# Re-layout of the small mixing stage: frequency pairs across partitions and even/odd kinds across PSUM banks, with reassigned banks, second mixing and shrink layouts

A Trainium2 kernel in raw Bass, reviewed for correctness before it was run.

## The reference

~~~python
import numpy as np
import jax
import jax.numpy as jnp
def _softmax(x, axis=-1):
    return jax.nn.softmax(x, axis=axis)
def _gelu(x):
    return jax.nn.gelu(x, approximate=True)
def _silu(x):
    return jax.nn.silu(x)
def _sigmoid(x):
    return jax.nn.sigmoid(x)
def _layernorm(x, axis=-1, eps=1e-5):
    m = jnp.mean(x, axis=axis, keepdims=True)
    v = jnp.var(x, axis=axis, keepdims=True)
    return (x - m) / jnp.sqrt(v + eps)
def _scatter_add(tgt, idx, src, axis=0):
    return tgt.at[idx].add(src)
def _segment_sum(src, seg, n):
    return jax.ops.segment_sum(src, seg, n)
kernel_name = 'mk_conv_seq_d1_conv_nhwc768_a81cee'
def setup_inputs(seed: int = 0):
    np.random.seed(seed)
    _w = jnp.asarray
    def _rec_inputs():
        import jax
        import jax.numpy as jnp
        _gk = jax.random.key(seed)
        x = -4.65e-05 + 0.9999 * jax.random.normal(jax.random.fold_in(_gk, 1), (4, 128, 128, 768), jnp.float32)
        return x
    x = _rec_inputs()
    def _L0_conv_setup():
        import jax, jax.numpy as jnp
        import numpy as np
        B, H, W, C = (4, 128, 128, 768)
        NUM_BLOCKS = 8
        BLOCK = C // NUM_BLOCKS
        HSF = 1
        SCALE = 0.02
        LAMBD = 0.01
        HARD_FRAC = 1.0
        def softshrink(v, lambd):
            return jnp.where(v > lambd, v - lambd, jnp.where(v < -lambd, v + lambd, 0.0))
        key = jax.random.key(seed)
        ks = jax.random.split(key, 5)
        return {'x': jax.random.normal(ks[0], (B, H, W, C), dtype=jnp.float32), 'w1': SCALE * jax.random.normal(ks[1], (2, NUM_BLOCKS, BLOCK, BLOCK * HSF), dtype=jnp.float32), 'b1': SCALE * jax.random.normal(ks[2], (2, NUM_BLOCKS, BLOCK * HSF), dtype=jnp.float32), 'w2': SCALE * jax.random.normal(ks[3], (2, NUM_BLOCKS, BLOCK * HSF, BLOCK), dtype=jnp.float32), 'b2': SCALE * jax.random.normal(ks[4], (2, NUM_BLOCKS, BLOCK), dtype=jnp.float32)}
    _L0_conv_all = _L0_conv_setup()
    _L0_conv_in = {k: v for k, v in _L0_conv_all.items() if k in ('w1', 'b1', 'w2', 'b2', )}
    del _L0_conv_all
    return {
        "x": x,
        "L0_conv_w1": _L0_conv_in["w1"],
        "L0_conv_b1": _L0_conv_in["b1"],
        "L0_conv_w2": _L0_conv_in["w2"],
        "L0_conv_b2": _L0_conv_in["b2"],
    }
def reference(x, L0_conv_w1, L0_conv_b1, L0_conv_w2, L0_conv_b2):
    import jax
    import jax.numpy as jnp
    def _L0_conv_ref(x, w1, b1, w2, b2):
        import jax, jax.numpy as jnp
        import numpy as np
        B, H, W, C = (4, 128, 128, 768)
        NUM_BLOCKS = 8
        BLOCK = C // NUM_BLOCKS
        HSF = 1
        SCALE = 0.02
        LAMBD = 0.01
        HARD_FRAC = 1.0
        def softshrink(v, lambd):
            return jnp.where(v > lambd, v - lambd, jnp.where(v < -lambd, v + lambd, 0.0))
        bias = x
        dtype = x.dtype
        xf = jnp.fft.rfft2(x.astype(jnp.float32), axes=(1, 2), norm='ortho')
        b, h, wf, c = xf.shape
        xf = xf.reshape(b, h, wf, NUM_BLOCKS, BLOCK)
        total_modes = H * W // 2 + 1
        kept = min(int(total_modes * HARD_FRAC), wf)
        xr = jnp.real(xf[:, :, :kept])
        xi = jnp.imag(xf[:, :, :kept])
        o1r = jax.nn.relu(jnp.einsum('bhwni,nio->bhwno', xr, w1[0]) - jnp.einsum('bhwni,nio->bhwno', xi, w1[1]) + b1[0])
        o1i = jax.nn.relu(jnp.einsum('bhwni,nio->bhwno', xi, w1[0]) + jnp.einsum('bhwni,nio->bhwno', xr, w1[1]) + b1[1])
        o2r = jnp.einsum('bhwno,noi->bhwni', o1r, w2[0]) - jnp.einsum('bhwno,noi->bhwni', o1i, w2[1]) + b2[0]
        o2i = jnp.einsum('bhwno,noi->bhwni', o1i, w2[0]) + jnp.einsum('bhwno,noi->bhwni', o1r, w2[1]) + b2[1]
        o2r = softshrink(o2r, LAMBD)
        o2i = softshrink(o2i, LAMBD)
        if kept < wf:
            pad = [(0, 0), (0, 0), (0, wf - kept), (0, 0), (0, 0)]
            o2r = jnp.pad(o2r, pad)
            o2i = jnp.pad(o2i, pad)
        xc = (o2r + 1j * o2i).reshape(b, h, wf, c)
        out = jnp.fft.irfft2(xc, s=(H, W), axes=(1, 2), norm='ortho').astype(dtype)
        return out + bias
    def _gn(v, G=32, eps=1e-5):
        B_, H_, W_, C_ = v.shape
        g = v.reshape(B_, H_, W_, G, C_ // G)
        m = jnp.mean(g, axis=(1, 2, 4), keepdims=True)
        s = jnp.var(g, axis=(1, 2, 4), keepdims=True)
        return ((g - m) / jnp.sqrt(s + eps)).reshape(v.shape)
    def _ln_c(v, eps=1e-6):
        m = jnp.mean(v, axis=-1, keepdims=True)
        s = jnp.var(v, axis=-1, keepdims=True)
        return (v - m) / jnp.sqrt(s + eps)
    def _ln_t(v, eps=1e-5):
        m = jnp.mean(v, axis=-1, keepdims=True)
        s = jnp.var(v, axis=-1, keepdims=True)
        return (v - m) / jnp.sqrt(s + eps)
    def _to_tokens(v):
        B_, H_, W_, C_ = v.shape
        return v.reshape(B_, H_ * W_, C_)
    def _from_tokens(t, like):
        return t.reshape(like.shape)
    x = _L0_conv_ref(x, L0_conv_w1, L0_conv_b1, L0_conv_w2, L0_conv_b2)
    return x
_drawn_inputs = setup_inputs
def setup_inputs(seed=0):
    import zlib
    import numpy as np
    out = dict(_drawn_inputs(seed))
    spreads = {}
    factors = {'L0_conv_b1': 8.0}
    for name, (base, spread) in spreads.items():
        noise = np.random.default_rng([zlib.crc32(name.encode()), seed]).standard_normal(out[name].shape)
        drawn = base * np.exp(spread * noise) if base else spread * noise
        out[name] = jnp.asarray(drawn.astype(out[name].dtype))
    for name, factor in factors.items():
        out[name] = (out[name] * factor).astype(out[name].dtype)
    return out
~~~

## The kernel before

This version passed the check below.

~~~python
from contextlib import ExitStack
import concourse.bass as bass
from concourse import mybir
ACT = mybir.ActivationFunctionType
ALU = mybir.AluOpType
F32 = mybir.dt.float32
F32R = mybir.dt.float32r
B, H, W, C = 4, 128, 128, 768
NB = 8
CB = C // NB
LAMBD = 0.01
HC = H // 2 + 1
HS = H // 2 - 1
HALF = 64
KW = W // 2 + 1
PAIRS = 2
STEPS = B * NB // PAIRS
BIG = 128
SMALL = 2 * CB - BIG
CUT = BIG - CB
CG = 4
LINE_SIZES = [CG] * 22 + [3, 2, 2, 1]
LINE_GROUPS = [(sum(LINE_SIZES[:i]), n) for i, n in enumerate(LINE_SIZES)]
NG = len(LINE_GROUPS)
assert sum(LINE_SIZES) == CB and NG % 2 == 0
RING_A = 6
RING_H = 6
def packer_a(g):
    return "act" if g < RING_A + 2 or g % 3 == 2 else "dve"
def packer_h(g):
    return "act" if g < RING_H or g % 3 == 2 else "dve"
def mover(stage, g):
    if stage == 0 and g < 4:
        return "act"
    return "dve" if g % 2 else "act"
def upto(owner, g, who):
    return sum(owner(i) == who for i in range(g + 1))
PACKED_A = {who: upto(packer_a, NG - 1, who) for who in ("act", "dve")}
PACKED_H = {who: upto(packer_h, NG - 1, who) for who in ("act", "dve")}
MOVED = {who: [upto(lambda g, s=s: mover(s, g), NG - 1, who) for s in (0, 1)] for who in ("act", "dve")}
GROUP_PAIRS = ([[(6, 7), (8, 9)], [(0, 64), (62, 63)]]
               + [[(k, k + 1), (k + 2, k + 3)] for k in range(10, 62, 4)]
               + [[(2, 3), (4, 5)], [(1, None)]])
NU = len(GROUP_PAIRS)
EDGES = 1
LATE = 12
FOLD_ROWS = 10
FOLDS = -(-HALF // FOLD_ROWS)
FOLD_AT = 4
PACK_AT = FOLD_AT + FOLDS
HG = 5
NF = HC // HG
STORE_AFTER = (1, 3, 5, 7, 9, 11, 12)
LOADS = 4
STORES = 2 * len(STORE_AFTER)
COLS = {}
_at = 0
for _name, _n in (("fwd_w", W), ("fwd_w_odd", W), ("fwd_h", H), ("inv_h", H), ("inv_w_even", W), ("inv_w_odd", W),
                  ("merge_even", H), ("merge_odd", H)):
    COLS[_name] = (_at, _at + _n)
    _at += _n
TABLE = _at
FWD = 2 * W
MIX = {}
_at = 0
for _name, _n in (("w1_big", 2 * CB), ("w2_big", 2 * CB), ("w1_small_big", BIG), ("w2_small", 2 * CB),
                  ("w1_small_small", 2 * SMALL), ("b1", 2), ("b2", 2 * CB)):
    MIX[_name] = (_at, _at + _n)
    _at += _n
MIXED = _at
def transform_table():
    import numpy as np
    def cos(a, b):
        k = np.outer(a, b) % 128
        v = np.cos(2 * np.pi * k / 128)
        v[(k == 32) | (k == 96)] = 0.0
        return v
    def sin(a, b):
        return cos(a, b) * 0 + np.where(np.outer(a, b) % 64 == 0, 0.0, np.sin(2 * np.pi * (np.outer(a, b) % 128) / 128))
    n = np.arange(128)
    kw = np.arange(1, 64)
    kh = np.concatenate([np.arange(0, 65), -np.arange(1, 64)])
    fwd_w = np.zeros((128, 128))
    fwd_w[:, 0] = 1.0
    fwd_w[:, 1] = 1.0 - 2.0 * (n % 2)
    fwd_w[:, 2::2] = cos(n, kw)
    fwd_w[:, 3::2] = -sin(n, kw)
    fwd_w_odd = np.zeros((128, 128))
    fwd_w_odd[:, 0:2] = -fwd_w[:, 0:2]
    fwd_w_odd[:, 2::2] = fwd_w[:, 3::2]
    fwd_w_odd[:, 3::2] = -fwd_w[:, 2::2]
    half = np.arange(0, 65)
    fwd_h = np.zeros((128, 128))
    fwd_h[0:63] = cos(kw, kh)
    fwd_h[63] = 0.5 - (kh % 2)
    fwd_h[64:127] = sin(kw[::-1], kh)
    fwd_h[127] = 0.5
    inv_h = np.concatenate([cos(kh, half), sin(kh, kw)], 1)
    inv_even = np.zeros((128, 128))
    inv_even[0] = 1.0
    inv_even[1] = 1.0 - 2.0 * (n % 2)
    inv_even[2::2] = 2.0 * cos(kw, n)
    inv_even[3::2] = -2.0 * sin(kw, n)
    inv_odd = np.zeros((128, 128))
    inv_odd[0] = -1.0
    inv_odd[1] = -(1.0 - 2.0 * (n % 2))
    inv_odd[2::2] = -2.0 * sin(kw, n)
    inv_odd[3::2] = -2.0 * cos(kw, n)
    flip = (kh[:, None] == -kh[None, :]) | ((kh[:, None] + kh[None, :]) == 128)
    eye = np.eye(128)
    merge_even = (eye + flip) / 2
    merge_odd = (eye - flip) / 2
    return np.concatenate([fwd_w / 128, fwd_w_odd / 128, fwd_h, inv_h, inv_even / 128, inv_odd / 128,
                           merge_even, merge_odd], 1).astype(np.float32)
def mixing_layout(w1, b1, w2, b2):
    import numpy as np
    w1, b1, w2, b2 = (np.asarray(a, dtype=np.float32) for a in (w1, b1, w2, b2))
    out = np.zeros((NB, 128, MIXED), np.float32)
    def part(name):
        a, b = MIX[name]
        return out[:, :, a:b]
    for name, w in (("w1_big", w1), ("w2_big", w2)):
        o = part(name)
        o[:, 0:CB, 0:CB], o[:, 0:CB, CB:] = w[0], w[1]
        o[:, CB:, 0:CB], o[:, CB:, CB:] = w[1][:, 0:CUT], w[0][:, 0:CUT]
    for lo in (0, SMALL):
        rows = slice(lo, lo + SMALL)
        o = part("w1_small_big")
        o[:, rows, 0:CB], o[:, rows, CB:] = w1[1][:, CUT:], w1[0][:, CUT:, 0:CUT]
        o = part("w2_small")
        o[:, rows, 0:CB], o[:, rows, CB:] = w2[1][:, CUT:], w2[0][:, CUT:]
        part("w1_small_small")[:, rows, rows] = w1[0][:, CUT:, CUT:]
        part("b1")[:, rows, 1] = b1[1][:, CUT:]
    part("b1")[:, 0:CB, 0], part("b1")[:, CB:, 0] = b1[0], b1[1][:, 0:CUT]
    part("b2")[:] = np.concatenate([b2[0], b2[1]], 1)[:, None, :]
    return out
def build(nc, x, mix, table, out):
    with ExitStack() as ctx:
        def sb(name, shape, dt=F32):
            return ctx.enter_context(nc.sbuf_tensor(name, shape, dt))
        def sem(name):
            return ctx.enter_context(nc.semaphore(name))
        tab = sb("tab", [128, TABLE])
        xs = [sb(f"x{p}", [W, H, CB]) for p in range(PAIRS)]
        ydg = sb("ydg", [128, 128, CB])
        yedge = sb("yedge", [128, 4, CB])
        row0 = sb("row0", [128, CB])
        wts = sb("wts", [128, MIXED])
        zbig = [sb(f"zbig{j}", [128, 4 * H]) for j in range(2)]
        zsmall = [sb(f"zsmall{j}", [128, 2 * H]) for j in range(2)]
        hbig = [sb(f"hbig{j}", [128, 4 * H]) for j in range(2)]
        hsmall = [sb(f"hsmall{j}", [128, 2 * H]) for j in range(2)]
        shrink_or_v = sb("shrink_or_v", [128, 4 * 4 * 2 * CB])
        biased = [shrink_or_v[:, j * 8 * CB:(j + 1) * 8 * CB] for j in range(2)]
        clamped = [shrink_or_v[:, (2 + j) * 8 * CB:(3 + j) * 8 * CB] for j in range(2)]
        ucopy = [shrink_or_v[:, j * HG * CB:(j + 1) * HG * CB].rearrange("p (h c) -> p h c", c=CB) for j in range(4)]
        edge = sb("edge", [128, 2, 2 * CB])
        ring_a = [sb(f"ring_a{j}", [W, CG, 128]) for j in range(RING_A)]
        ring_h = [sb(f"ring_h{j}", [128, CG, 128]) for j in range(RING_H)]
        ps = ctx.enter_context(nc.psum_tensor("ps", [128, 8, 512], F32))
        fwd_loaded = sem("fwd_loaded")
        table_loaded = sem("table_loaded")
        cleared = sem("cleared")
        x_loaded = [sem(f"x_loaded{p}") for p in range(PAIRS)]
        stored = [sem(f"stored{p}") for p in range(PAIRS)]
        weights_loaded = sem("weights_loaded")
        signs_set = sem("signs_set")
        row0_done = sem("row0_done")
        row0_copied = sem("row0_copied")
        row0_moved = sem("row0_moved")
        pair_sums = sem("pair_sums")
        pairs_folded = sem("pairs_folded")
        line_packed_act = sem("line_packed_act")
        line_packed_dve = sem("line_packed_dve")
        line_done = sem("line_done")
        line_act = sem("line_act")
        line_dve = sem("line_dve")
        edges_copied = sem("edges_copied")
        zbig_done = sem("zbig_done")
        zsmall_done = sem("zsmall_done")
        zbig_ready = sem("zbig_ready")
        zsmall_ready = sem("zsmall_ready")
        small_mixed = sem("small_mixed")
        big_mixed = sem("big_mixed")
        hid_ready = sem("hid_ready")
        mix2_done = sem("mix2_done")
        bias_done = sem("bias_done")
        clamp_done = sem("clamp_done")
        shrunk = sem("shrunk")
        merge_done = sem("merge_done")
        merged = sem("merged")
        packed_act = sem("packed_act")
        packed_dve = sem("packed_dve")
        tail_packed = sem("tail_packed")
        u_done = sem("u_done")
        v_done = sem("v_done")
        uv_ready = sem("uv_ready")
        plus_ready = sem("plus_ready")
        y_ready = sem("y_ready")
        line_pack_sems = {"act": line_packed_act, "dve": line_packed_dve}
        pack_sems = {"act": packed_act, "dve": packed_dve}
        line_sems = {"act": line_act, "dve": line_dve}
        def mat(name):
            a, b = COLS[name]
            return tab[:, a:b]
        def mix_part(name):
            a, b = MIX[name]
            return wts[:, a:b]
        ZBIG_BANK, ZSMALL_BANK, BIG_BANK, SMALL_BANK, OUT_BANK, E_BANK = 0, 1, 2, 4, 5, 7
        ROW0_BANK = 2
        def line_bank(stage, g):
            return (g + ROW0_BANK + 1) % 8 if stage == 0 else g % 8
        def lines_before(q, stage, g):
            return 2 * NG * q + stage * NG + g
        def moved_count(q, stage, g, who):
            return sum(MOVED[who]) * q + (MOVED[who][0] if stage else 0) + upto(lambda i: mover(stage, i), g, who)
        def wait_moved(engine, q, stage, g):
            who = mover(stage, g)
            engine.wait_ge(line_sems[who], moved_count(q, stage, g, who))
        def line_moves(stage, g):
            c, n = LINE_GROUPS[g]
            rows = 127 if stage == 0 else 128
            return (ydg[0:rows, :, c:c + n],
                    ps[0:rows, line_bank(stage, g), 0:n * 128].rearrange("p (c k) -> p k c", c=n))
        def fold_rows(i):
            return max(FOLD_ROWS * i, 1), min(FOLD_ROWS * i + FOLD_ROWS, HALF)
        def line_pack_moves(p, g):
            c, n = LINE_GROUPS[g]
            return ring_a[g % RING_A][:, 0:n, 0:127], xs[p][:, 1:128, c:c + n].rearrange("p h c -> p c h")
        def pack_moves(g, a=0, b=128):
            c, n = LINE_GROUPS[g]
            return ring_h[g % RING_H][:, 0:n, a:b], ydg[:, a:b, c:c + n].rearrange("p k c -> p c k")
        def spectrum(kw):
            if kw in (0, KW - 1):
                return yedge, (0 if kw == 0 else 2)
            return ydg, 2 * kw
        def evens(u):
            return [a for a, _ in GROUP_PAIRS[u]]
        def odds(u):
            return [b for _, b in GROUP_PAIRS[u] if b is not None]
        def big_cols(u):
            return (len(evens(u)) + len(odds(u))) * H
        def out_banks(u):
            bank = ZBIG_BANK if u == NU - 2 else OUT_BANK
            return slice(bank, bank + 2)
        def out_bank(u, i):
            return range(8)[out_banks(u)][i]
        def small_rows(u):
            return BIG if odds(u) else SMALL
        def odd_rows(g):
            return max(HG * g, 1), min(HG * g + HG, H // 2)
        def mirror(t, a, b):
            return t[:, H - a:H - b:-1, :]
        with nc.Block() as block:
            @block.sync
            def _(sp):
                sp.dma_start(tab[:, 0:FWD], table[:, 0:FWD]).then_inc(fwd_loaded, 16)
                def load_x(n, b, p):
                    src = x[bass.ds(b, 1), :, :, bass.ds(n * CB, CB)].rearrange("o h w c -> (o w) h c")
                    for i in range(LOADS):
                        rows = slice(i * H // LOADS, (i + 1) * H // LOADS)
                        sp.dma_start(xs[p][:, rows, :], src[:, rows, :]).then_inc(x_loaded[p], 16)
                def load_weights(n):
                    sp.dma_start(wts[:], mix[bass.ds(n, 1)].rearrange("o p c -> (o p) c")).then_inc(weights_loaded, 16)
                load_x(0, 0, 0)
                sp.dma_start(tab[:, FWD:TABLE], table[:, FWD:TABLE]).then_inc(table_loaded, 16)
                load_weights(0)
                load_x(0, 1, 1)
                def step(t, last):
                    for p in range(PAIRS):
                        q = t * PAIRS + p
                        if p == PAIRS - 1 and not last:
                            sp.wait_ge(shrunk, NU * q + NU)
                            load_weights((q + 1) // B)
                        b = q % B
                        dst = out[bass.ds(b, 1), :, :, bass.ds(q // B * CB, CB)].rearrange("o h w c -> (o w) h c")
                        a = 0
                        for g in STORE_AFTER:
                            e = HG * (g + 1)
                            sp.wait_ge(y_ready, NF * q + NF + g + 1)
                            sp.dma_start(dst[:, a:e, :], xs[p][:, a:e, :]).then_inc(stored[p], 16)
                            lo, hi = H - min(e, H // 2) + 1, H - max(a, 1) + 1
                            sp.dma_start(dst[:, lo:hi, :], xs[p][:, lo:hi, :]).then_inc(stored[p], 16)
                            a = e
                        sp.wait_ge(stored[p], (t + 1) * 16 * STORES)
                        if not last:
                            load_x((q + PAIRS) // B, (q + PAIRS) % B, p)
                with sp.Fori(0, STEPS - 1) as t:
                    step(t, False)
                step(STEPS - 1, True)
            @block.tensor
            def _(pe):
                def forward_lines(q, p):
                    pe.wait_ge(uv_ready, NF * q + NF - 3)
                    pe.wait_ge(pairs_folded, FOLDS * (q + 1))
                    pe.matmul(ps[:, ROW0_BANK, 0:CB], mat("fwd_w"), xs[p][:, 0, :],
                              start=True, stop=True).then_inc(row0_done, 1)
                    for g in range(NG):
                        bank = line_bank(0, g)
                        if g == 7:
                            pe.wait_ge(row0_copied, q + 1)
                        elif g > 7:
                            wait_moved(pe, q, 0, g - 8)
                        elif g % 2:
                            pe.wait_ge(uv_ready, NF * q + NF - 3 + (g + 1) // 2)
                        who = packer_a(g)
                        pe.wait_ge(line_pack_sems[who], PACKED_A[who] * q + upto(packer_a, g, who))
                        for j in range(LINE_GROUPS[g][1]):
                            o = ps[:, bank, j * 128:(j + 1) * 128]
                            slot = ring_a[g % RING_A][:, j, :]
                            pe.matmul(o[0:HALF], slot[:, 0:HALF], mat("fwd_w"), start=True, stop=True)
                            mm = pe.matmul(o[HALF:127], slot[:, HALF:127], mat("fwd_w_odd"), start=True, stop=True)
                        mm.then_inc(line_done, 1)
                def inverse_lines(q):
                    for g in range(NG):
                        if g >= 8:
                            wait_moved(pe, q, 1, g - 8)
                        who = packer_h(g)
                        pe.wait_ge(pack_sems[who], PACKED_H[who] * q + upto(packer_h, g, who))
                        if g < RING_H:
                            pe.wait_ge(tail_packed, RING_H * q + g + 1)
                        for j in range(LINE_GROUPS[g][1]):
                            mm = pe.matmul(ps[:, line_bank(1, g), j * 128:(j + 1) * 128], ring_h[g % RING_H][:, j, :],
                                           mat("inv_h"), start=True, stop=True)
                        mm.then_inc(line_done, 1)
                def lines_moved(q, stage):
                    for who in ("act", "dve"):
                        pe.wait_ge(line_sems[who], moved_count(q, stage, NG - 1, who))
                def fwd_big(q, u):
                    if u == EDGES:
                        pe.wait_ge(edges_copied, q + 1)
                    if u:
                        pe.wait_ge(zbig_ready, NU * q + u)
                    for k, kw in enumerate(evens(u) + odds(u)):
                        t, s = spectrum(kw)
                        mm = pe.matmul(ps[:, ZBIG_BANK, k * H:(k + 1) * H],
                                       t[:, s:s + 2, :].rearrange("p k c -> p (k c)")[:, 0:BIG], mat("fwd_h"),
                                       start=True, stop=True)
                    mm.then_inc(zbig_done, 1)
                def fwd_small(q, u):
                    if u:
                        pe.wait_ge(zsmall_ready, NU * q + u)
                    for k, pair in enumerate(GROUP_PAIRS[u]):
                        for i, kw in enumerate(pair):
                            if kw is not None:
                                t, s = spectrum(kw)
                                mm = pe.matmul(ps[i * SMALL:(i + 1) * SMALL, ZSMALL_BANK, k * H:(k + 1) * H],
                                               t[:, s + 1, CUT:CB], mat("fwd_h"), start=True, stop=True)
                    mm.then_inc(zsmall_done, 1)
                def halves_of(u):
                    n = len(evens(u)) * H
                    return n, [(0, 0, n)] + ([(1, n, 2 * n)] if odds(u) else [])
                def mix1_whole(q, u):
                    pe.wait_ge(zbig_ready, NU * q + u + 1)
                    pe.wait_ge(zsmall_ready, NU * q + u + 1)
                    if u:
                        pe.wait_ge(hid_ready, NU * q + u)
                    n, halves = halves_of(u)
                    for i, a, b in halves:
                        pe.matmul(ps[:, BIG_BANK + i, 0:n], mix_part("w1_big")[:, 0:BIG], zbig[u % 2][:, a:b],
                                  start=True, stop=False)
                    r = small_rows(u)
                    pe.matmul(ps[0:r, SMALL_BANK, 0:n], mix_part("w1_small_small")[0:r, 0:r], zsmall[u % 2][0:r, 0:n],
                              start=True, stop=False)
                def mix1_columns(q, u):
                    n, halves = halves_of(u)
                    for i, a, b in halves:
                        mm = pe.matmul(ps[i * SMALL:(i + 1) * SMALL, SMALL_BANK, 0:n],
                                       mix_part("w1_big")[:, BIG:2 * CB], zbig[u % 2][:, a:b], start=False, stop=True)
                    mm.then_inc(small_mixed, 1)
                def mix1_rows(q, u):
                    n, halves = halves_of(u)
                    for i, a, b in halves:
                        half = slice(i * SMALL, (i + 1) * SMALL)
                        mm = pe.matmul(ps[:, BIG_BANK + i, 0:n], mix_part("w1_small_big")[half],
                                       zsmall[u % 2][half, 0:n], start=False, stop=True)
                    mm.then_inc(big_mixed, 1)
                def mix2_rows(q, u):
                    pe.wait_ge(hid_ready, NU * q + u + 1)
                    if u == NU - 2:
                        pe.wait_ge(zbig_ready, NU * (q + 1))
                        pe.wait_ge(zsmall_ready, NU * (q + 1))
                    elif u:
                        pe.wait_ge(bias_done, NU * q + min(u, NU - 2))
                    for k, pair in enumerate(GROUP_PAIRS[u]):
                        for i in range(2 if pair[1] is not None else 1):
                            half = slice(i * SMALL, (i + 1) * SMALL)
                            pe.matmul(ps[:, out_bank(u, i), k * 2 * CB:(k + 1) * 2 * CB],
                                      hsmall[u % 2][half, k * H:(k + 1) * H],
                                      mix_part("w2_small")[half], start=k == 0, stop=False, skip_group_check=True)
                def mix2_whole(q, u):
                    n = len(evens(u))
                    for k in range(n + len(odds(u))):
                        o = ps[:, out_bank(u, k // n), k % n * 2 * CB:(k % n + 1) * 2 * CB]
                        mm = pe.matmul(o, hbig[u % 2][:, k * H:(k + 1) * H], mix_part("w2_big"),
                                       start=False, stop=True, skip_group_check=True)
                    mm.then_inc(mix2_done, 1)
                def merge(q):
                    pe.wait_ge(shrunk, NU * q + EDGES + 1)
                    o = ps[:, E_BANK, 0:2 * CB].rearrange("p (k c) -> p k c", k=2)
                    pe.matmul(o, mat("merge_even"), edge[:, :, 0:CB], start=True, stop=False)
                    pe.matmul(o, mat("merge_odd"), edge[:, :, CB:2 * CB], start=False, stop=True).then_inc(merge_done, 1)
                def keep_warm(q, n):
                    pe.wait_ge(bias_done, NU * q + NU - 2)
                    for i in range(n):
                        pe.matmul(ps[:, OUT_BANK + 1, 0:H], mat("inv_h"), mat("fwd_h"), start=True, stop=True)
                def rows(q, g):
                    bank = 2 * (g % 4)
                    if g >= 4:
                        pe.wait_ge(uv_ready, NF * q + NF + g - 3)
                    a, b = odd_rows(g)
                    pe.matmul(ps[:, bank + 1, 0:(b - a) * CB], mat("inv_w_odd"),
                              ydg[:, HC + a - 1:HC + b - 1, :].rearrange("p h c -> p (h c)"),
                              start=True, stop=True).then_inc(v_done, 1)
                    pe.matmul(ps[:, bank, 0:HG * CB], mat("inv_w_even"),
                              ydg[:, HG * g:HG * g + HG, :].rearrange("p h c -> p (h c)"),
                              start=True, stop=True).then_inc(u_done, 1)
                pe.wait_ge(fwd_loaded, 16)
                pe.wait_ge(cleared, 1)
                with pe.Fori(0, STEPS) as t:
                    for p in range(PAIRS):
                        q = t * PAIRS + p
                        forward_lines(q, p)
                        pe.wait_ge(table_loaded, 16)
                        lines_moved(q, 0)
                        pe.wait_ge(row0_moved, 32 * (q + 1))
                        for it in range(NU):
                            fwd_big(q, it)
                            if it == 1 and p == 0:
                                pe.wait_ge(signs_set, t + 1)
                            if it >= 1:
                                mix1_whole(q, it - 1)
                            fwd_small(q, it)
                            if it >= 1:
                                mix1_columns(q, it - 1)
                                mix1_rows(q, it - 1)
                            if it >= 2:
                                mix2_rows(q, it - 2)
                                mix2_whole(q, it - 2)
                        mix2_rows(q, NU - 2)
                        mix2_whole(q, NU - 2)
                        mix1_whole(q, NU - 1)
                        mix1_columns(q, NU - 1)
                        mix1_rows(q, NU - 1)
                        keep_warm(q, 2)
                        mix2_rows(q, NU - 1)
                        mix2_whole(q, NU - 1)
                        merge(q)
                        keep_warm(q, 3)
                        inverse_lines(q)
                        lines_moved(q, 1)
                        for g in range(NF):
                            rows(q, g)
            @block.scalar
            def _(act):
                def pack_lines(q, p, g):
                    if g >= RING_A:
                        act.wait_ge(line_done, lines_before(q, 0, g - RING_A) + 1)
                    act.copy(*line_pack_moves(p, g)).then_inc(line_packed_act, 1)
                def pack(q, g):
                    act.wait_ge(line_done, lines_before(q, 1, g - RING_H) + 1)
                    act.copy(*pack_moves(g)).then_inc(packed_act, 1)
                def lines(q, p, stage):
                    for g in range(NG):
                        if mover(stage, g) == "act":
                            act.wait_ge(line_done, lines_before(q, stage, g) + 1)
                            act.copy(*line_moves(stage, g)).then_inc(line_act, 1)
                        n = g + (RING_H if stage else RING_A)
                        if n < NG and (packer_h if stage else packer_a)(n) == "act":
                            if stage:
                                pack(q, n)
                            else:
                                pack_lines(q, p, n)
                def move_row0(q):
                    act.wait_ge(row0_done, q + 1)
                    act.copy(row0[:], ps[:, ROW0_BANK, 0:CB]).then_inc(row0_copied, 1)
                    act.wait_ge(row0_copied, q + 1)
                    act.dma_start(ydg[127:128, :, :], row0[:]).then_inc(row0_moved, 16)
                    act.dma_start(yedge[127:128, 0:4:2, :],
                                  row0[0:2]).then_inc(row0_moved, 16)
                def early_pack(q, g):
                    act.wait_ge(shrunk, NU * q + NU - 2)
                    act.copy(*pack_moves(g, LATE, 128)).then_inc(packed_act, 1)
                def copy_big(q, u):
                    act.wait_ge(zbig_done, NU * q + u + 1)
                    if u >= 2:
                        act.wait_ge(big_mixed, NU * q + u - 1)
                    n = big_cols(u)
                    act.copy(zbig[u % 2][:, 0:n], ps[:, ZBIG_BANK, 0:n]).then_inc(zbig_ready, 1)
                def relu(q, u):
                    if u >= 2:
                        act.wait_ge(mix2_done, NU * q + u - 1)
                    n, r = len(evens(u)) * H, small_rows(u)
                    b1 = mix_part("b1")
                    act.wait_ge(small_mixed, NU * q + u + 1)
                    act.activation(hsmall[u % 2][0:r, 0:n], ps[0:r, SMALL_BANK, 0:n], ACT.Relu, bias=b1[0:r, 1:2])
                    act.wait_ge(big_mixed, NU * q + u + 1)
                    halves = big_cols(u) // n
                    act.activation(hbig[u % 2][:, 0:halves * n].rearrange("p (i n) -> p i n", i=halves),
                                   ps[:, BIG_BANK:BIG_BANK + halves, 0:n], ACT.Relu,
                                   bias=b1[:, 0:1]).then_inc(hid_ready, 1)
                def step(t, last):
                    for p in range(PAIRS):
                        q = t * PAIRS + p
                        move_row0(q)
                        lines(q, p, 0)
                        if p == 0:
                            act.wait_ge(weights_loaded, (t + 1) * 16)
                            a, b = MIX["w1_big"][0], MIX["w2_big"][1]
                            w = wts[CB:BIG, a:b].rearrange("p (i c) -> p i c", i=2)[:, :, 0:CB]
                            act.mul(w, w, -1.0)
                            a = MIX["w1_small_big"][0]
                            w = wts[:, a:a + 2 * BIG].rearrange("p (i c) -> p i c", i=2)[:, :, 0:CB]
                            act.mul(w, w, -1.0).then_inc(signs_set, 1)
                        for it in range(NU + 1):
                            if it < NU:
                                copy_big(q, it)
                            if it == NU:
                                early_pack(q, 0)
                            if it >= 1:
                                relu(q, it - 1)
                            if PACK_AT <= it < PACK_AT + RING_A and not (last and p == PAIRS - 1):
                                act.wait_ge(pairs_folded, FOLDS * (q + 2))
                                pack_lines(q + 1, 1 - p, it - PACK_AT)
                        early_pack(q, 1)
                        act.wait_ge(merge_done, q + 1)
                        act.copy(ydg[:, 0:2, :].rearrange("p k c -> p (k c)"),
                                 ps[:, E_BANK, 0:2 * CB]).then_inc(merged, 1)
                        for g in range(2, RING_H):
                            early_pack(q, g)
                        act.wait_ge(merged, q + 1)
                        act.wait_ge(shrunk, NU * q + NU)
                        lines(q, p, 1)
                act.wait_ge(cleared, 1)
                act.wait_ge(pairs_folded, FOLDS)
                for g in range(RING_A):
                    pack_lines(0, 0, g)
                with act.Fori(0, STEPS - 1) as t:
                    step(t, False)
                step(STEPS - 1, True)
            @block.vector
            def _(dve):
                def fold(q, p, i):
                    a, b = fold_rows(i)
                    xp, xm = xs[p][:, a:b, :], mirror(xs[p], a, b)
                    if i == 0:
                        edges = xs[p][:, 0:HALF + 1:HALF, :]
                        dve.tensor_tensor(edges, edges, edges, ALU.add)
                    dve.tensor_tensor(xp, xp, xm, ALU.add).then_inc(pair_sums, 1)
                    dve.wait_ge(pair_sums, FOLDS * q + i + 1)
                    dve.scalar_tensor_tensor(xm, xm, -2.0, xp, ALU.mult, ALU.add).then_inc(pairs_folded, 1)
                def pack_lines(q, p, g):
                    dve.wait_ge(line_done, lines_before(q, 0, g - RING_A) + 1)
                    dve.tensor_copy(*line_pack_moves(p, g)).then_inc(line_packed_dve, 1)
                def pack(q, g):
                    dve.wait_ge(line_done, lines_before(q, 1, g - RING_H) + 1)
                    dve.tensor_copy(*pack_moves(g)).then_inc(packed_dve, 1)
                def lines(q, p, stage):
                    for g in range(NG):
                        if mover(stage, g) == "dve":
                            dve.wait_ge(line_done, lines_before(q, stage, g) + 1)
                            dve.tensor_copy(*line_moves(stage, g)).then_inc(line_dve, 1)
                        if stage == 0:
                            n = g + RING_A
                            if n < NG and packer_a(n) == "dve":
                                pack_lines(q, p, n)
                        else:
                            n = g + RING_H
                            if n < NG and packer_h(n) == "dve":
                                pack(q, n)
                def copy_edges(q):
                    for who in ("act", "dve"):
                        dve.wait_ge(line_sems[who], moved_count(q, 0, NG - 1, who))
                    dve.tensor_copy(yedge[0:HALF, 0:4:2, :], ydg[0:HALF, 0:2, :])
                    dve.tensor_copy(yedge[HALF:127, 1:4:2, :], ydg[HALF:127, 0:2, :]).then_inc(edges_copied, 1)
                def copy_small(q, u):
                    dve.wait_ge(zsmall_done, NU * q + u + 1)
                    if u >= 2:
                        dve.wait_ge(big_mixed, NU * q + u - 1)
                    n, r = len(GROUP_PAIRS[u]) * H, small_rows(u)
                    dve.tensor_copy(zsmall[u % 2][0:r, 0:n], ps[0:r, ZSMALL_BANK, 0:n]).then_inc(zsmall_ready, 1)
                def shrink(q, u):
                    ne, no = len(evens(u)), len(odds(u))
                    halves = 2 if no else 1
                    n = halves * ne * 2 * CB
                    v, c = biased[u % 2][:, 0:n], clamped[u % 2][:, 0:n]
                    def parts(t):
                        return t.rearrange("p (i k c) -> p i k c", i=halves, c=2 * CB)
                    d = ps[:, out_banks(u), 0:ne * 2 * CB][:, 0:halves].rearrange("p i (k c) -> p i k c", c=2 * CB)
                    b2 = mix_part("b2").rearrange("p (i k c) -> p i k c", i=1, k=1).broadcast_to([128, halves, ne, 2 * CB])
                    dve.wait_ge(mix2_done, NU * q + u + 1)
                    if u >= 2:
                        dve.wait_ge(shrunk, NU * q + u - 1)
                    else:
                        dve.wait_ge(y_ready, NF * q + NF)
                    dve.tensor_tensor(parts(v), d, b2, ALU.add).then_inc(bias_done, 1)
                    dve.wait_ge(bias_done, NU * q + u + 1)
                    dve.tensor_scalar(c, v, LAMBD, -LAMBD, ALU.min, ALU.max).then_inc(clamp_done, 1)
                    dve.wait_ge(clamp_done, NU * q + u + 1)
                    first = 0
                    if u == EDGES:
                        dve.tensor_tensor(edge[:], parts(v)[:, :, 0, :], parts(c)[:, :, 0, :], ALU.subtract)
                        first = 1
                    lo = 2 * evens(u)[first]
                    dst = ydg[:, lo:lo + 2 * halves * (ne - first), :].rearrange("p (k i r) c -> p i k (r c)", i=halves, r=2)
                    dve.tensor_tensor(dst, parts(v)[:, :, first:ne, :], parts(c)[:, :, first:ne, :],
                                      ALU.subtract).then_inc(shrunk, 1)
                def add_halves(q, p, g):
                    a, b = odd_rows(g)
                    xm = mirror(xs[p], a, b)
                    u, v = (ps[:, 2 * (g % 4) + i, 0:HG * CB].rearrange("p (h c) -> p h c", c=CB) for i in (0, 1))
                    dve.wait_ge(v_done, NF * q + g + 1)
                    dve.scalar_tensor_tensor(xm, xm, 0.5, v[:, 0:b - a, :], ALU.mult, ALU.add)
                    dve.wait_ge(u_done, NF * q + g + 1)
                    if g >= 4:
                        dve.wait_ge(y_ready, NF * q + NF + g - 3)
                    lo = a - HG * g
                    for h in (0, HALF):
                        if HG * g <= h < HG * g + HG:
                            dve.scalar_tensor_tensor(xs[p][:, h, :], xs[p][:, h, :], 0.5, u[:, h - HG * g, :],
                                                     ALU.mult, ALU.add)
                    dve.scalar_tensor_tensor(ucopy[g % 4][:, 0:b - a, :], xs[p][:, a:b, :], 0.5, u[:, lo:lo + b - a, :],
                                             ALU.mult, ALU.add).then_inc(uv_ready, 1)
                def subtract(q, p, g):
                    a, b = odd_rows(g)
                    xm = mirror(xs[p], a, b)
                    dve.wait_ge(plus_ready, NF * q + g + 1)
                    dve.tensor_tensor(xm, ucopy[g % 4][:, 0:b - a, :], xm, ALU.subtract).then_inc(y_ready, 1)
                def step(t, last):
                    for p in range(PAIRS):
                        q = t * PAIRS + p
                        lines(q, p, 0)
                        copy_edges(q)
                        for it in range(NU + 2):
                            if it < NU:
                                copy_small(q, it)
                            if it >= 2:
                                shrink(q, it - 2)
                            if FOLD_AT <= it < FOLD_AT + FOLDS and not (last and p == PAIRS - 1):
                                if it == FOLD_AT:
                                    dve.wait_ge(x_loaded[1 - p], (t + 1 + p) * 16 * LOADS)
                                fold(q + 1, 1 - p, it - FOLD_AT)
                        dve.wait_ge(merged, q + 1)
                        dve.wait_ge(shrunk, NU * q + NU)
                        for g in range(RING_H):
                            dve.tensor_copy(*pack_moves(g, 0, LATE)).then_inc(tail_packed, 1)
                        lines(q, p, 1)
                        for g in range(NF + 2):
                            if g < NF:
                                add_halves(q, p, g)
                            if g >= 2:
                                subtract(q, p, g - 2)
                dve.memset(yedge[:], 0.0).then_inc(cleared, 1)
                dve.memset(clamped[0][0:1, 0:1], 0.0).then_inc(uv_ready, NF)
                dve.memset(clamped[1][0:1, 0:1], 0.0).then_inc(y_ready, NF)
                dve.wait_ge(uv_ready, NF)
                dve.wait_ge(y_ready, NF)
                dve.wait_ge(cleared, 1)
                dve.wait_ge(x_loaded[0], 16 * LOADS)
                for i in range(FOLDS):
                    fold(0, 0, i)
                with dve.Fori(0, STEPS - 1) as t:
                    step(t, False)
                step(STEPS - 1, True)
            @block.gpsimd
            def _(pool):
                def step(t):
                    for p in range(PAIRS):
                        q = t * PAIRS + p
                        for g in range(NF):
                            a, b = odd_rows(g)
                            pool.wait_ge(uv_ready, NF * q + NF + g + 1)
                            pool.tensor_tensor(xs[p][:, a:b, :], ucopy[g % 4][:, 0:b - a, :], mirror(xs[p], a, b),
                                               ALU.add).then_inc(plus_ready, 1)
                with pool.Fori(0, STEPS) as t:
                    step(t)
def kernel(x, L0_conv_w1, L0_conv_b1, L0_conv_w2, L0_conv_b2):
    import numpy as np
    import concourse.bacc as bacc
    from concourse.bass_utils import run_bass_kernel_spmd
    nc = bacc.Bacc("TRN2", target_bir_lowering=False, num_devices=1)
    arrays = {"x": x, "mix": mixing_layout(L0_conv_w1, L0_conv_b1, L0_conv_w2, L0_conv_b2),
              "table": transform_table()}
    arrays = {name: np.ascontiguousarray(a) for name, a in arrays.items()}
    args = [nc.dram_tensor(f"in_{name}", a.shape, mybir.dt.from_np(a.dtype), kind="ExternalInput").ap()
            for name, a in arrays.items()]
    out = nc.dram_tensor("out", (B, H, W, C), F32, kind="ExternalOutput").ap()
    build(nc, *args, out)
    r = run_bass_kernel_spmd(nc, [{f"in_{name}": a for name, a in arrays.items()}], core_ids=[0])
    return r.results[0]["out"]
~~~

## The change

The change replaces the block-diagonal 128×128 small-to-small matmul of the first mixing layer with four 64×64 quarter-array matmuls, one per pair and kind. Each quarter accumulates onto a column matmul that opens its group in its own bank and partition half. Pair index now selects the partition half of the small hidden activations and the output bank of the second layer, so matmuls from different row halves write different banks and the four frequencies of a group come out in spectrum order. The shrink step can then write its result as one contiguous run. The small stage takes banks 4 and 5, the outputs move to 6 and 7, and the edge merge reuses bank 2.

~~~diff
--- before.py
+++ after.py
@@ -205,9 +205,10 @@
             return tab[:, a:b]
         def mix_part(name):
             a, b = MIX[name]
             return wts[:, a:b]
-        ZBIG_BANK, ZSMALL_BANK, BIG_BANK, SMALL_BANK, OUT_BANK, E_BANK = 0, 1, 2, 4, 5, 7
+        ZBIG_BANK, ZSMALL_BANK, BIG_BANK, SMALL_BANK, OUT_BANK = 0, 1, 2, 4, 6
+        E_BANK = BIG_BANK
         ROW0_BANK = 2
         def line_bank(stage, g):
             return (g + ROW0_BANK + 1) % 8 if stage == 0 else g % 8
         def lines_before(q, stage, g):
@@ -245,9 +246,11 @@
             return slice(bank, bank + 2)
         def out_bank(u, i):
             return range(8)[out_banks(u)][i]
         def small_rows(u):
-            return BIG if odds(u) else SMALL
+            return SMALL * len(GROUP_PAIRS[u])
+        def kinds(u):
+            return 2 if odds(u) else 1
         def odd_rows(g):
             return max(HG * g, 1), min(HG * g + HG, H // 2)
         def mirror(t, a, b):
             return t[:, H - a:H - b:-1, :]
@@ -346,32 +349,35 @@
                                 t, s = spectrum(kw)
                                 mm = pe.matmul(ps[i * SMALL:(i + 1) * SMALL, ZSMALL_BANK, k * H:(k + 1) * H],
                                                t[:, s + 1, CUT:CB], mat("fwd_h"), start=True, stop=True)
                     mm.then_inc(zsmall_done, 1)
-                def halves_of(u):
-                    n = len(evens(u)) * H
-                    return n, [(0, 0, n)] + ([(1, n, 2 * n)] if odds(u) else [])
                 def mix1_whole(q, u):
                     pe.wait_ge(zbig_ready, NU * q + u + 1)
                     pe.wait_ge(zsmall_ready, NU * q + u + 1)
                     if u:
                         pe.wait_ge(hid_ready, NU * q + u)
-                    n, halves = halves_of(u)
-                    for i, a, b in halves:
-                        pe.matmul(ps[:, BIG_BANK + i, 0:n], mix_part("w1_big")[:, 0:BIG], zbig[u % 2][:, a:b],
-                                  start=True, stop=False)
-                    r = small_rows(u)
-                    pe.matmul(ps[0:r, SMALL_BANK, 0:n], mix_part("w1_small_small")[0:r, 0:r], zsmall[u % 2][0:r, 0:n],
-                              start=True, stop=False)
+                    n = len(evens(u)) * H
+                    for i in range(kinds(u)):
+                        pe.matmul(ps[:, BIG_BANK + i, 0:n], mix_part("w1_big")[:, 0:BIG],
+                                  zbig[u % 2][:, i * n:(i + 1) * n], start=True, stop=False)
+                def small_out(i, k):
+                    return ps[k * SMALL:(k + 1) * SMALL, SMALL_BANK + i, 0:H]
                 def mix1_columns(q, u):
-                    n, halves = halves_of(u)
-                    for i, a, b in halves:
-                        mm = pe.matmul(ps[i * SMALL:(i + 1) * SMALL, SMALL_BANK, 0:n],
-                                       mix_part("w1_big")[:, BIG:2 * CB], zbig[u % 2][:, a:b], start=False, stop=True)
+                    n = len(evens(u)) * H
+                    for i in range(kinds(u)):
+                        for k in range(len(GROUP_PAIRS[u])):
+                            pe.matmul(small_out(i, k), mix_part("w1_big")[:, BIG:2 * CB],
+                                      zbig[u % 2][:, i * n + k * H:i * n + (k + 1) * H], start=True, stop=False)
+                def mix1_quarters(q, u):
+                    for k in range(len(GROUP_PAIRS[u])):
+                        for i in range(kinds(u)):
+                            half = slice(i * SMALL, (i + 1) * SMALL)
+                            mm = pe.matmul(small_out(i, k), mix_part("w1_small_small")[half, half],
+                                           zsmall[u % 2][half, k * H:(k + 1) * H], start=False, stop=True)
                     mm.then_inc(small_mixed, 1)
                 def mix1_rows(q, u):
-                    n, halves = halves_of(u)
-                    for i, a, b in halves:
+                    n = len(evens(u)) * H
+                    for i in range(kinds(u)):
                         half = slice(i * SMALL, (i + 1) * SMALL)
                         mm = pe.matmul(ps[:, BIG_BANK + i, 0:n], mix_part("w1_small_big")[half],
                                        zsmall[u % 2][half, 0:n], start=False, stop=True)
                     mm.then_inc(big_mixed, 1)
@@ -381,23 +387,25 @@
                         pe.wait_ge(zbig_ready, NU * (q + 1))
                         pe.wait_ge(zsmall_ready, NU * (q + 1))
                     elif u:
                         pe.wait_ge(bias_done, NU * q + min(u, NU - 2))
-                    for k, pair in enumerate(GROUP_PAIRS[u]):
-                        for i in range(2 if pair[1] is not None else 1):
-                            half = slice(i * SMALL, (i + 1) * SMALL)
-                            pe.matmul(ps[:, out_bank(u, i), k * 2 * CB:(k + 1) * 2 * CB],
-                                      hsmall[u % 2][half, k * H:(k + 1) * H],
-                                      mix_part("w2_small")[half], start=k == 0, stop=False, skip_group_check=True)
+                    for i in range(kinds(u)):
+                        for k in range(len(GROUP_PAIRS[u])):
+                            half = slice(k * SMALL, (k + 1) * SMALL)
+                            pe.matmul(ps[:, out_bank(u, k), i * 2 * CB:(i + 1) * 2 * CB],
+                                      hsmall[u % 2][half, i * H:(i + 1) * H],
+                                      mix_part("w2_small")[half], start=i == 0, stop=False, skip_group_check=True)
                 def mix2_whole(q, u):
                     n = len(evens(u))
-                    for k in range(n + len(odds(u))):
-                        o = ps[:, out_bank(u, k // n), k % n * 2 * CB:(k % n + 1) * 2 * CB]
-                        mm = pe.matmul(o, hbig[u % 2][:, k * H:(k + 1) * H], mix_part("w2_big"),
-                                       start=False, stop=True, skip_group_check=True)
+                    for k in range(n):
+                        for i in range(kinds(u)):
+                            mm = pe.matmul(ps[:, out_bank(u, k), i * 2 * CB:(i + 1) * 2 * CB],
+                                           hbig[u % 2][:, (i * n + k) * H:(i * n + k + 1) * H], mix_part("w2_big"),
+                                           start=False, stop=True, skip_group_check=True)
                     mm.then_inc(mix2_done, 1)
                 def merge(q):
                     pe.wait_ge(shrunk, NU * q + EDGES + 1)
+                    pe.wait_ge(hid_ready, NU * q + NU)
                     o = ps[:, E_BANK, 0:2 * CB].rearrange("p (k c) -> p k c", k=2)
                     pe.matmul(o, mat("merge_even"), edge[:, :, 0:CB], start=True, stop=False)
                     pe.matmul(o, mat("merge_odd"), edge[:, :, CB:2 * CB], start=False, stop=True).then_inc(merge_done, 1)
                 def keep_warm(q, n):
@@ -432,16 +440,18 @@
                                 mix1_whole(q, it - 1)
                             fwd_small(q, it)
                             if it >= 1:
                                 mix1_columns(q, it - 1)
+                                mix1_quarters(q, it - 1)
                                 mix1_rows(q, it - 1)
                             if it >= 2:
                                 mix2_rows(q, it - 2)
                                 mix2_whole(q, it - 2)
                         mix2_rows(q, NU - 2)
                         mix2_whole(q, NU - 2)
                         mix1_whole(q, NU - 1)
                         mix1_columns(q, NU - 1)
+                        mix1_quarters(q, NU - 1)
                         mix1_rows(q, NU - 1)
                         keep_warm(q, 2)
                         mix2_rows(q, NU - 1)
                         mix2_whole(q, NU - 1)
@@ -489,12 +499,13 @@
                     act.copy(zbig[u % 2][:, 0:n], ps[:, ZBIG_BANK, 0:n]).then_inc(zbig_ready, 1)
                 def relu(q, u):
                     if u >= 2:
                         act.wait_ge(mix2_done, NU * q + u - 1)
-                    n, r = len(evens(u)) * H, small_rows(u)
+                    n, r, m = len(evens(u)) * H, small_rows(u), kinds(u)
                     b1 = mix_part("b1")
                     act.wait_ge(small_mixed, NU * q + u + 1)
-                    act.activation(hsmall[u % 2][0:r, 0:n], ps[0:r, SMALL_BANK, 0:n], ACT.Relu, bias=b1[0:r, 1:2])
+                    act.activation(hsmall[u % 2][0:r, 0:m * H].rearrange("p (i n) -> p i n", i=m),
+                                   ps[0:r, SMALL_BANK:SMALL_BANK + m, 0:H], ACT.Relu, bias=b1[0:r, 1:2])
                     act.wait_ge(big_mixed, NU * q + u + 1)
                     halves = big_cols(u) // n
                     act.activation(hbig[u % 2][:, 0:halves * n].rearrange("p (i n) -> p i n", i=halves),
                                    ps[:, BIG_BANK:BIG_BANK + halves, 0:n], ACT.Relu,
@@ -576,19 +587,18 @@
                 def copy_small(q, u):
                     dve.wait_ge(zsmall_done, NU * q + u + 1)
                     if u >= 2:
                         dve.wait_ge(big_mixed, NU * q + u - 1)
-                    n, r = len(GROUP_PAIRS[u]) * H, small_rows(u)
+                    n, r = len(GROUP_PAIRS[u]) * H, SMALL * kinds(u)
                     dve.tensor_copy(zsmall[u % 2][0:r, 0:n], ps[0:r, ZSMALL_BANK, 0:n]).then_inc(zsmall_ready, 1)
                 def shrink(q, u):
-                    ne, no = len(evens(u)), len(odds(u))
-                    halves = 2 if no else 1
-                    n = halves * ne * 2 * CB
+                    ne, m = len(evens(u)), kinds(u)
+                    n = ne * m * 2 * CB
                     v, c = biased[u % 2][:, 0:n], clamped[u % 2][:, 0:n]
                     def parts(t):
-                        return t.rearrange("p (i k c) -> p i k c", i=halves, c=2 * CB)
-                    d = ps[:, out_banks(u), 0:ne * 2 * CB][:, 0:halves].rearrange("p i (k c) -> p i k c", c=2 * CB)
-                    b2 = mix_part("b2").rearrange("p (i k c) -> p i k c", i=1, k=1).broadcast_to([128, halves, ne, 2 * CB])
+                        return t.rearrange("p (k i c) -> p k i c", i=m, c=2 * CB)
+                    d = ps[:, out_banks(u), 0:m * 2 * CB][:, 0:ne].rearrange("p k (i c) -> p k i c", c=2 * CB)
+                    b2 = mix_part("b2").rearrange("p (k i c) -> p k i c", i=1, k=1).broadcast_to([128, ne, m, 2 * CB])
                     dve.wait_ge(mix2_done, NU * q + u + 1)
                     if u >= 2:
                         dve.wait_ge(shrunk, NU * q + u - 1)
                     else:
@@ -598,14 +608,13 @@
                     dve.tensor_scalar(c, v, LAMBD, -LAMBD, ALU.min, ALU.max).then_inc(clamp_done, 1)
                     dve.wait_ge(clamp_done, NU * q + u + 1)
                     first = 0
                     if u == EDGES:
-                        dve.tensor_tensor(edge[:], parts(v)[:, :, 0, :], parts(c)[:, :, 0, :], ALU.subtract)
+                        dve.tensor_tensor(edge[:], parts(v)[:, 0], parts(c)[:, 0], ALU.subtract)
                         first = 1
-                    lo = 2 * evens(u)[first]
-                    dst = ydg[:, lo:lo + 2 * halves * (ne - first), :].rearrange("p (k i r) c -> p i k (r c)", i=halves, r=2)
-                    dve.tensor_tensor(dst, parts(v)[:, :, first:ne, :], parts(c)[:, :, first:ne, :],
-                                      ALU.subtract).then_inc(shrunk, 1)
+                    lo, n = 2 * evens(u)[first], first * m * 2 * CB
+                    dst = ydg[:, lo:lo + 2 * m * (ne - first), :].rearrange("p k c -> p (k c)")
+                    dve.tensor_tensor(dst, v[:, n:], c[:, n:], ALU.subtract).then_inc(shrunk, 1)
                 def add_halves(q, p, g):
                     a, b = odd_rows(g)
                     xm = mirror(xs[p], a, b)
                     u, v = (ps[:, 2 * (g % 4) + i, 0:HG * CB].rearrange("p (h c) -> p h c", c=CB) for i in (0, 1))
~~~

## The check

The check is the build for the chip, then a run in the instruction-level simulator with its race detector on. The run must end, and the outputs must be finite and agree with the reference within bounds. The ways it can end:

A. it passes
B. a data race: two accesses to the same memory (SBUF, PSUM or DRAM) that nothing orders, a PSUM bank conflict among them
C. a semaphore race: a wait that different increments can meet, or an increment or clear that is not ordered with a wait and can change what the wait sees
D. deadlock or hang: instructions wait on each other for ever, whether the build finds the cycle, the simulator stops, or the run times out
E. NaN or inf turns up in an output or on the way
F. wrong values: finite, but they differ from the reference by more than the check allows
G. a read of memory that was never written or still holds another tile's data, or an access out of bounds
H. the build refuses the kernel: no space, an operand or instruction that the hardware rules do not allow, or a check of the builder such as low-precision accumulation
I. the chip stops the program with an error

## The review, before the run

Constants: `SMALL`=64, `CUT`=32, `NU`=17. Every group has two pairs and two kinds except u=16, `[(1, None)]`, with one of each.

**PSUM banks.** The map is ZBIG 0, ZSMALL 1, BIG 2–3, SMALL 4–5, OUT 6–7, with `E_BANK = BIG_BANK`.
- Banks 4–5: `mix1_columns` and `mix1_quarters` write after `pe.wait_ge(hid_ready, NU * q + u)` in `mix1_whole`. ACT reads after `small_mixed`, which now sits on the last quarter. `hid_ready` is on the second activation, behind the small one on the same engine, as before.
- At u=0 there is no such wait, but `lines_moved(q, 0)` has drained all banks.
- Banks 6–7: `mix2_rows` waits `bias_done` at NU*q + min(u, 15). u=15 goes to banks 0–1 behind `zbig_ready` and `zsmall_ready` at NU*(q+1). u=16 uses bank 6 only.
- `keep_warm` writes bank 7 after 15 biases, so u=14's read is over. The u=16 shrink slices `[:, 0:ne]` with ne=1, which is bank 6 alone.
- Bank 2: `merge` waits `hid_ready` at NU*q + NU, so the last ReLU read is finished. Inverse line g=2 writes bank 2 again. PE has by then waited for `tail_packed`, which DVE raises only after `dve.wait_ge(merged, q + 1)`, so ACT's merge copy is ordered before it.

**Accumulation bits.** Each `small_out(i, k)` is a distinct bank × pair of quadrants. A start on partitions 0–63 therefore does not clear 64–127, by the quadrant rule on the Trainium skill's PSUM page. Each start in `mix1_columns` has one exactly matching stop in `mix1_quarters`. In `mix2_rows`, `start=i == 0` clears bank 6+k. The i=1 columns 192:384 then overwrite, and `mix2_whole` accumulates over both.

**Row tiles.** Quarters with i=0 and i=1 write different banks. `mix2_rows` sends half k to bank k. No bank × quadrant receives two row tiles in either function.

**Indices.**
- `zbig` holds evens then odds. `i * n + k * H` with n=256 selects pair k of kind i, and `(i * n + k) * H` in `mix2_whole` matches the ReLU output.
- `zsmall` keeps kinds on partitions, so `copy_small` uses `SMALL * kinds(u)`. `hsmall` has pairs on partitions, so `small_rows` is `SMALL * len(GROUP_PAIRS[u])`.
- `w1_small_small[half, half]`, `w2_small[half]` and column 1 of `b1` are duplicated on both halves, so either meaning of the halves gets the right values.
- At u=16 only rows 0–63 are written and read; there is no uninitialised read.

**Shrink.** `v` is ordered (k i c). For u=0 this is frequencies 6, 7, 8, 9: 768 values into slots 12–19. For u=1, `edge` takes k=0 (0 and 64), and `v[:, 384:]` goes to slots 124–127, 384 values on each side. For u=16, n=0 and 192 values go to slots 2–3. Reassigning `n` after `v` and `c` are formed is harmless. The bias operands keep three free dimensions.

**Semaphores.** Each stage still increments once per u: 17 per image for `small_mixed`, `big_mixed`, `hid_ready`, `mix2_done` and `shrunk`. The added `hid_ready` wait in `merge` repeats one that PE has already passed in `mix2_rows`, so it adds no cycle.

**Buffer reuse.** `copy_small` and `copy_big` wait `big_mixed` of u−2. `mix1_rows` still issues after columns and quarters, so it covers their reads. `relu` waits `mix2_done` of u−2, which covers `hsmall` and `hbig`.

**Numerics.** Same fp32 products, with only the accumulation order changed.

**Least trusted place.** `mix1_columns` leaves two groups open in one bank on disjoint partition halves, without `skip_group_check`. A group check that ignored partitions could object. The old code closed its 128-row small group by halves without that flag and passed, which speaks for tracking by partition. Next are the off-diagonal 64×64 fp32 tiles; their operand starts at 0 and 64 are legal.

Chances: A 88%, B 3%, C 1%, D 1%, E 1%, F 2%, G 1%, H 3%, I 0%.

Forecast: A

## The result

The version passed the check. It also gave the right result on a Trainium2 chip.

## Which parts matter

Each of these was run through the same check:

- the change without its part at lines 400 to 436 (from `o = ps[:, E_BANK, 0:2 * CB].rearrange("p (k c) -> p k c", k=2)`) of the kernel before: deadlocked ("DeadlockException: Deadlock detected! / simulate(): machine quiescent with 43 timeline(s) still parked — deadlock: /   core 0 I-2888: parked on SemWait { wait: SyncWait { sync_type: semaphore, id: 124, ant_name: Some("small_mixed"), wait_mode: sem_ge_reg, wait_value: None, wait_reg: Some("Activation_tmp_2879") }, receive_overhead_ns: 8 }")
- the change without its part at lines 580 to 607 (from `n, r = len(GROUP_PAIRS[u]) * H, small_rows(u)`) of the kernel before: gave wrong values ("output 0 (4, 128, 128, 768): relative error 4.020e-02 (under 2e-2 is asked for); farthest at (2, 52, 70, 169): -0.4466208815574646 for -0.11689925193786621")

## Why

The change is one rotation of layout. The pair index `k` moves to the partition half of the small hidden rows and to the output bank. The kind index `i` moves into the columns of both. It holds because writers and readers turned together; the run with the old `shrink` shows what a reader left behind does, and the other run shows what a missing call does.

**Increment of `small_mixed`.** The increment moved from `mix1_columns` to the end of `mix1_quarters`. The first left-out part, counted from the hunk headers, holds the new wait in `merge` and the call of `mix1_quarters` inside the loop. The call after the loop lies outside it.
- In code order, PE at it=1 issues the columns and rows of u=0, now with no `small_mixed` increment. At it=2 it reaches `pe.wait_ge(hid_ready, NU * q + u)` in `mix1_whole` for u=1.
- ACT at it=1 runs `copy_big`, then `relu` for u=0, whose first wait that must be met is `act.wait_ge(small_mixed, NU * q + u + 1)`. Its `hid_ready` increment comes after that wait.
- So ACT waits for PE's increment and PE waits for ACT's. The one remaining increment stands behind PE's wait. The message names `small_mixed` in an Activation wait.

**Frequency order in `shrink`.** `mix2_rows` and `mix2_whole` put pair k in bank 6+k (banks 0 and 1 for u=15) and kind i at columns `i * 2 * CB`. The new shrink reads (k i c), which is spectrum order.
- The second left-out part restores the old reading, with the bank as kind and the column as pair. In each full group this exchanges the two middle frequencies: 7 and 8 for u=0.
- For u=1 it exchanges 64 and 62, so `edge` receives 62 in place of 64.
- All shapes still fit, and nothing is unwritten or unordered. The run gave only wrong values, at 4.020e-02 against 2e-2. The margin is plausibly small because the reference adds `x` back.
- The `copy_small` edit in the same part cannot be the cause. `small_rows(u)` and `SMALL * kinds(u)` are both 128 for u below 16 and both 64 for u=16.

**Row tiles and PSUM bits.** `mix1_quarters` sends row half i to bank 4+i, and `mix2_rows` sends row half k to output bank k. No bank takes two row halves within either function. Two groups are open in bank 4 at once, on partitions 0–63 and 64–127. By the Trainium skill's page "PSUM — Partial Sum Buffer", a start clears only the bank × quadrants it writes, so the groups are independent. `start=i == 0` opens each output bank once. Leaving it as `k == 0` would have left bank 7 unopened (not run).

**Bank of the edge merge.** With the outputs in 6–7, `keep_warm` writes `OUT_BANK + 1`, which is bank 7. `keep_warm(q, 3)` follows `merge` on PE with no wait on ACT's copy. Leaving the merge in bank 7 would have let it overwrite or race that copy (not run). In bank 2, the last ReLU read is ordered by `hid_ready` at NU*q + NU. ACT's copy comes before the inverse lines through `merged` and then `tail_packed`.

**Not settled.**
- The new `hid_ready` wait in `merge` was never removed alone. `mix2_rows` for u=16 already waits for the same value, so it looks redundant.
- Neither run isolates the bank moves or the partition halves of the open groups. What covers them is the whole change, which passed the check and gave the right result on the chip.
- No run shown measures speed.

## On a chip

Nothing shown says whether the simulator's pass rules out matmuls of different row tiles meeting at once in one bank × quadrant, which the Trainium skill's page "PSUM — Partial Sum Buffer" says raises an error or, for very narrow outputs, gives silently wrong sums. The code keeps row halves in separate banks, and the chip run reported gave the right result. Nothing shown says how many chip runs were made.

## The review in hindsight

The forecast was right. Two steps decided it.

The first was following the (k i c) order through `shrink` with real frequencies: 6, 7, 8, 9 into slots 12–19, and for u=1 the pair 0 and 64 into `edge`. The run with the old shrink, which failed with wrong values, shows that this was a place where a slip could get past the ordering checks.

The second was noting that `small_mixed` "now sits on the last quarter" and counting 17 increments per image. The run without the loop's call to `mix1_quarters` deadlocked on exactly that semaphore.

The place it trusted least, two groups open in one bank on disjoint partition halves without `skip_group_check`, was accepted. It had argued this from the earlier version, which closed its small group by halves.

One gap did not alter the outcome. The review checked `keep_warm` on bank 7 against the shrink reads of u=14 and u=16. It did not say that `keep_warm(q, 3)` comes after `merge` and writes `OUT_BANK + 1`, which is why the merge could not stay in bank 7 once the outputs moved to 6–7.

## What to carry to other kernels

When a change swaps which index selects the bank and which selects the column, follow a few concrete items from producer to final slot. A consumer left in the old order can still fit every shape, as it did here, where it showed only as 4.020e-02 against a limit of 2e-2. When an increment moves into a new function, check that every place that relied on the old increment, in the loop and after it, calls the new function, because one missing call deadlocked this kernel. Matmuls of different row tiles that can run at the same time must not write the same PSUM bank × quadrant, so a new partition layout for an operand can dictate the output bank.
